# A change to a kernel

A Trainium2 kernel in raw Bass. Each change is traced through the code before it is run; then its result is given, and at the end why.

## The kernel

This version passes the check below. Parts that the changes do not touch are left out, as marked.

~~~python
from contextlib import ExitStack
import concourse.bass as bass
from concourse import mybir
F32 = mybir.dt.float32
BF16 = mybir.dt.bfloat16
F16 = mybir.dt.float16
I32 = mybir.dt.int32
U32 = mybir.dt.uint32
U16 = mybir.dt.uint16
ALU = mybir.AluOpType
ACT = mybir.ActivationFunctionType
AX = mybir.AxisListType
# ... lines 13 to 16 left out
ARENA = 52900
SMALL = 3420
class Handoff:
    def __init__(self, ready, freed, slots, first=0):
        self.ready, self.freed, self.slots, self.first = ready, freed, slots, first
    def after(self, jobs):
        assert jobs % 2 == 0
        return Handoff(self.ready, self.freed, self.slots, self.first + jobs)
    def wait_free(self, pe, q):
        if q >= self.slots:
            p = self.first + q - self.slots
# ... lines 28 to 30 left out
    def wait_filled(self, eng, q):
        eng.wait_ge(self.ready, self.first + q + 1)
    def taken(self, ins, q):
        ins.then_inc(self.freed[q % 2], 1)
    def wait_all_taken(self, eng, n):
        eng.wait_ge(self.freed[0], (self.first + n) // 2)
        eng.wait_ge(self.freed[1], (self.first + n) // 2)
class Chain:
    def __init__(self, eng, sem):
        self.eng, self.sem, self.n = eng, sem, 0
# ... lines 41 to 44 left out
    def wait(self, but=0):
        if self.n > but:
# ... lines 47 to 53 stand in the diff
    T = N // NT
    E = src.shape[0]
    EC = E // T
    H1, C1 = a_src1.shape
    H2, C2 = a_src2.shape
    NH = 12
    DG = 3
    G = -(-N // DG)
    NBK = NT * DG
# ... lines 63 to 68 stand in the diff
    NTM = (2 * N + NE * (P - 1)) // P
    assert T * NT == N and T * EC == E and T <= P and G <= 512 and NTM % 2 == 1
    NG = [(i * G, min(G, N - i * G)) for i in range(DG)]
    with ExitStack() as ctx:
        def sem(name):
            return ctx.enter_context(nc.semaphore(name))
        arena = ctx.enter_context(nc.sbuf_tensor("arena", [P, ARENA], F32))
        ps = [ctx.enter_context(nc.psum_tensor(f"bank{i}", [P, 512], F32)) for i in range(8)]
        def words(off, n, dt=F32):
            v = arena[:, off:off + n]
            return v if dt == F32 else v.bitcast(dt)
        small_at = [0]
        def small(n, dt=F32):
# ... lines 82 to 84 left out
            assert small_at[0] <= SMALL, small_at
# ... lines 86 to 95 left out
        later = small(EC, BF16)
# ... lines 97 to 107 left out
        s1 = small(NT * 8).rearrange("p (t h s a) -> p t h s a", t=NT, h=2, s=2)
# ... lines 109 to 114 left out
        s02 = small(2 * NT).rearrange("p (b t) -> p b t", b=2)
        rec = small(NT)
        slot_i = small(EC, I32)
        edge_v = small(EC, I32)
        bucket_row = small(NCH)
        offs_i = small(NCH, I32)
# ... lines 121 to 125 left out
        D0 = C0 + KD * N
        E0 = D0 + KD * N
        G0 = E0 + 776 * KD
# ... lines 129 to 134 stand in the diff
        mixed_dram = scratch("mixed_rows", [N, D], F32)
        xg_dram = scratch("expert_in", [NTM * P, D], F32)
        yg_dram = scratch("expert_out", [NTM * P, D], F32)
# ... lines 138 to 158 left out
        s_slot = sem("slots_ready")
        s_inval = sem("table_invalid")
        s_invmem = sem("invalid_words")
        s_scat = sem("edges_scattered")
        s_tabin = sem("table_in")
        s_wa = sem("wa_ready")
        s_h1ones = sem("h1_ones")
# ... lines 166 to 171 stand in the diff
        XT = Handoff(sem("banks_filled"), [sem("banks_taken_act"), sem("banks_taken_dve")], 4)
        HH = XT.after(4 * NT)
        xs = words(A0, NT * D).rearrange("p (t d) -> p t d", t=NT)
        rescale = words(B0, N).rearrange("p (t m) -> p t m", t=NT)
        var2 = words(B0 + N, NT)
        std2 = words(B0 + N + NT, NT)
        rstd2 = words(B0 + N + 2 * NT, NT)
        avec = words(F0 + 4 * C1, 2 * D)
        xnT = words(C0, KD * N).rearrange("p (k n) -> p k n", k=KD)
        xmT = words(D0, KD * N).rearrange("p (k n) -> p k n", k=KD)
        w1x = words(E0, 776 * KD).rearrange("p (k h n) -> p k h n", k=KD, h=2)
        h1 = words(F0, 772 * NT).rearrange("p (t h c) -> p t h c", t=NT, h=H1)
        ttr_junk = words(F0, 4 * C1).rearrange("p (b c) -> p b c", b=4)
        g = G0
        onehot = words(g, EC * NBK // 2, BF16).rearrange("p (c b) -> p c b", c=EC)
        g += EC * NBK // 2
        base0 = words(g, EC * NBK // 2, BF16).rearrange("p (c b) -> p c b", c=EC)
        g += EC * NBK // 2
        EC1 = EC - P
        base1 = words(g, EC1 * NBK // 2, BF16).rearrange("p (c b) -> p c b", c=EC1)
        g += EC1 * NBK // 2
        ef = words(g, 6 * EC).rearrange("p (i c) -> p i c", i=6)
        src_i, dst_i, src_f, dst_f, st_f, dg_f = [ef[:, i, :] for i in range(6)]
        g += 6 * EC
# ... lines 196 to 203 left out
        cmpb = words(g, NCH // 2, BF16)
        g += NCH // 2
# ... lines 206 to 236 left out
        counts = counts_flat.rearrange("p (t n) -> p t n", t=NT)
# ... lines 238 to 281 left out
        s_mixout = [sem(f"mix_out{i}") for i in range(2)]
        m = A0 + CW16
        out1_at = m
        out1 = [words(m + h * NT * C1, NT * C1).rearrange("p (t c) -> p t c", t=NT) for h in range(H1)]
        m += H1 * NT * C1
        assert m <= F0
        m = C0
        mask = words(m, NT * N // 2, BF16).rearrange("p (t n) -> p t n", t=NT)
        m += NT * N // 2
        NPT = 3
        lat0 = m
        ptile = words(m, NPT * N).rearrange("p (b n) -> p b n", b=NPT)
        m += NPT * N
        ubuf = words(m, 2 * N).rearrange("p (b n) -> p b n", b=2)
        res0 = m
        m += 2 * N
        tbuf = words(m, 2 * N).rearrange("p (b n) -> p b n", b=2)
        m += 2 * N
        rowbuf = words(m, 3 * N).rearrange("p (b n) -> p b n", b=3)
# ... lines 301 to 313 stand in the diff
        m = F0 + NT * H2 * (C2 + 1)
        out2 = words(m, NT * H2 * C2).rearrange("p (t h c) -> p t h c", t=NT, h=H2)
        m += NT * H2 * C2
        out2T = words(m, H2 * N).rearrange("p (h n) -> p h n", h=H2)
        m += H2 * N
        assert m <= C0
        x2 = words(A0, NT * D).rearrange("p (t d) -> p t d", t=NT)
# ... lines 321 to 336 left out
        s_u = sem("head_u")
        s_t = sem("head_t")
# ... lines 339 to 342 left out
        s_hout = sem("head_out")
        s_h2ones = sem("h2_ones")
        OT = HH.after(2 * NT)
# ... lines 346 to 350 left out
        for first, H in ((0, H1), (H1, H2)):
# ... lines 352 to 354 left out
        def row_no(kind, n):
            return row_order.index((kind, n))
# ... lines 357 to 400 left out
        def route(n, dt=F32):
# ... lines 402 to 404 left out
            assert route_at[0] <= route1, (route_at, route1)
# ... lines 406 to 429 left out
        eend = route(1)
        ecmp = route(NTM, BF16)
# ... lines 432 to 443 stand in the diff
        s_lg = sem("logits_psum")
        s_lgsb = sem("logits_sb")
# ... lines 446 to 497 left out
        def ffn_sync(sp):
            sp.wait_ge(s_hout, NT * (H1 + H2))
# ... lines 500 to 505 left out
            sp.wait_ge(s_zero, 16 * NTM)
# ... lines 507 to 510 left out
            sp.wait_ge(s_fin_taken, 2 * NT)
# ... lines 512 to 524 left out
        def ffn_pool(pool):
# ... lines 526 to 532 left out
            pool.wait_ge(s_zero, 16 * NTM)
# ... lines 534 to 540 left out
            pool.wait_ge(s_yout[0], 16 * (NTM // 2 + 1))
            pool.wait_ge(s_yout[1], 16 * (NTM // 2))
# ... lines 543 to 548 left out
        def ffn_pe(pe):
            pe.wait_ge(s_fin_taken, 2 * NT)
# ... lines 551 to 614 left out
            tp.matmul(ps[7][0:1, 0:NTM], ones_b[0:NE, 0:1], ecmp[0:NE, 0:NTM], start=True, stop=True).then_inc(s_bk, 1)
# ... lines 616 to 678 left out
        def ffn_act(act):
            act.wait_ge(s_stats, 3)
            sc.activation(std[0:T], mv[0:T, :, 1], ACT.Sqrt, bias=epst[0:T]).then_inc(s_std, 1)
# ... lines 682 to 688 left out
            sc.activation(ex2[0:T], ex2[0:T], ACT.Exp).then_inc(s_exout, 1)
            act.wait_ge(s_sgb, 16)
            sc.activation(alpha[0:T], lg[0:T, :, NE], ACT.Sigmoid, bias=sgb[0:T]).then_inc(s_exout, 1)
            def shared_silu(t):
# ... lines 693 to 695 left out
                sc.activation(sg_s[0:T, t % 2], ps[2 * (t % 2)][0:T, 0:HS], ACT.Silu).then_inc(s_ssil, 1)
            def shared_hT(t):
# ... lines 698 to 700 left out
                sc.activation(sg_hT[:, t % 2].rearrange("p k n -> p (k n)"), ps[4 + t % 2][:, 0:KS * T], ACT.Copy).then_inc(s_shTs, 1)
# ... lines 702 to 715 left out
            def tile(j, b):
# ... lines 717 to 719 left out
                for i in range(2):
                    act.wait_ge(s_g, 2 * j + 1 + i)
                    sc.activation(gs[:, b, i * 384:(i + 1) * 384], ps[i][:, 0:384], ACT.Silu).then_inc(s_silu, 1)
# ... lines 723 to 727 left out
                sc.activation(yb[:, b, 0:384], ps[4][:, 0:384], ACT.Copy).then_inc(s_ya, 1)
# ... lines 729 to 736 left out
        def ffn_dve(dve, step, norm_stats):
            stt = dv.scalar_tensor_tensor
            dve.wait_ge(s_fin_taken, 2 * NT)
            norm_stats(x2).then_inc(s_stats, 1)
# ... lines 741 to 752 left out
            dve.wait_ge(s_zero, 16 * NTM)
# ... lines 754 to 781 left out
            dv.tensor_scalar(ecmp[0:NE, 0:NTM], iota[0:NE, 0:NTM], eend[0:NE], None, ALU.is_ge).then_inc(s_cmp, 1)
# ... lines 783 to 793 left out
            dv.tensor_scalar(etile_i[0:1], ps[7][0:1, 0:NTM], float(NE - 1), None, ALU.min).then_inc(s_et, 1)
# ... lines 795 to 815 left out
            def shared_out(t):
                for hf in range(2):
                    dve.wait_ge(s_sdn, 2 * t + hf + 1)
                    cols = x2[0:T, t, hf * 384:(hf + 1) * 384]
                    stt(out=cols, in0=ps[6 + hf][0:T, 0:384], scalar=alpha[0:T, t:t + 1], in1=cols,
# ... lines 821 to 844 left out
            for q in range(2 * NT):
                t, k = q // 2, q % 2
                dve.wait_ge(s_gath[q % NGB], 16 * (q // NGB + 1))
                if k:
# ... lines 849 to 854 stand in the diff
            sp.dma_start(dst_i.bitcast(I32)[0:T], dst.rearrange("(p c) -> p c", p=T)).then_inc(s_edges, 16)
            for g in range(5):
                rows_dma(sp, xs[0:T, 2 * g:2 * g + 2], x_rows[:, 2 * g:2 * g + 2], s_x[g])
            sp.dma_start(avec[:, 0:D], a_src1.rearrange("h c -> (h c)").partition_broadcast(P)).then_inc(s_avec, 16)
# ... lines 859 to 864 stand in the diff
            sp.dma_start(wq[:, :, :], w_qkv[:, 0:D].rearrange("(k p) n -> p k n", p=P)).then_inc(s_wq, 16)
            sp.wait_ge(s_slot, 1)
# ... lines 867 to 869 left out
            sp.wait_ge(s_scat, 16 * EC)
# ... lines 871 to 879 left out
            sp.wait_ge(s_den, KD * DG)
            load_wout(1)
            sp.wait_ge(s_mixT, KD * DG)
            sp.dma_start(w2x[:, :, 0:192], W2.rearrange("(k p) n -> p k n", p=P)).then_inc(s_w2, 16)
            sp.dma_start(avec2[:, 0:192], a_src2.rearrange("h c -> (h c)").partition_broadcast(P)).then_inc(s_w2, 16)
            sp.dma_start(avec2[:, 192:384], a_dst2.rearrange("h c -> (h c)").partition_broadcast(P)).then_inc(s_w2, 16)
            for q in range(2 * NT):
                hf, t = q // NT, q % NT
# ... lines 888 to 893 stand in the diff
                sp.wait_ge(s_mixout[i], 32 * NT)
            sp.wait_ge(s_ptused, NT * (H1 + H2))
            sp.wait_ge(s_t, NT * (H1 + H2))
            sp.wait_ge(s_e, NT * (H1 + H2))
            for t in range(NT):
                if t >= 2:
# ... lines 900 to 905 stand in the diff
            step = Chain(pool, s_pool)
# ... lines 907 to 922 left out
            pl.affine_select(out=later, in_=later, compare_op=ALU.is_ge, fill=0.0, base=-1,
                             pattern=[[1, EC]], channel_multiplier=-1).then_inc(s_const, 1)
# ... lines 925 to 930 left out
            pool.wait_ge(s_slot, 1)
# ... lines 932 to 937 stand in the diff
            def transposes(which):
# ... lines 939 to 971 left out
            def chunk_buckets():
                pe.wait_ge(s_cmp, 1)
                tp.matmul(ps[4][0:1, 64:64 + NCH], ones_b[0:NBK, 0:1], cmpb[0:NBK, 0:NCH], start=True, stop=True).then_inc(s_bk, 1)
# ... lines 975 to 980 left out
            for b in range(NBK):
                ins = tp.matmul(ps[5][0:EC1, b:b + 1], onehot[0:T, P:EC, b], ones_b[0:T, 0:1], start=True, stop=True)
# ... lines 983 to 986 left out
            for t in range(NT):
                for hf in range(2):
                    q = 2 * t + hf
                    HH.wait_free(pe, q)
# ... lines 991 to 993 left out
                    HH.filled(ins)
                if t == 0:
                    edge_counts()
                elif t == 1:
                    edge_starts()
                elif 2 * t - 3 <= RJ:
                    edge_rank(2 * t - 4)
# ... lines 1001 to 1006 stand in the diff
                pe.wait_ge(s_kfeat, 2 * t + 2)
# ... lines 1008 to 1014 left out
            for t in range(NT):
                for hf in range(2):
                    if t >= 1:
                        pe.wait_ge(s_kexp, 2 * (t - 1) + hf + 1)
                    for k in range(KD):
                        ins = tp.matmul(ps[hf][0:T, 0:384], xnT[:, k, t * T:(t + 1) * T],
                                        wkv[:, k, hf * 384:(hf + 1) * 384], start=(k == 0), stop=(k == KD - 1))
                    ins.then_inc(s_kready, 1)
                for hf in range(2):
                    if t >= 1:
                        pe.wait_ge(s_vsb, 2 * (t - 1) + hf + 1)
                    for k in range(KD):
                        ins = tp.matmul(ps[2 + hf][0:T, 0:384], xnT[:, k, t * T:(t + 1) * T],
# ... lines 1028 to 1033 left out
            steps = [(mb, i) for mb in range(KD) for i in range(DG)]
            def attend(s):
                mb, i = steps[s]
                n0, n = NG[i]
# ... lines 1038 to 1042 left out
            def chunk_products(i):
                for j in range(2 * i, min(2 * i + 2, NCH)):
                    pe.wait_ge(s_ohb, j + 1)
                    if j >= 2:
                        pe.wait_ge(s_acc, j - 1)
                    tp.matmul(ps[4 + j % 2][0:T, 0:G], ohs[:, j % 4, 0:T], ohd[:, j % 4, 0:G],
                              start=True, stop=True).then_inc(s_cps, 1)
            pe.wait_ge(s_kexp, 2 * NT)
            pe.wait_ge(s_vsb, 2 * NT)
            pair = 0
            for s, (mb, i) in enumerate(steps):
                n0, n = NG[i]
                if s >= 2:
                    pe.wait_ge(s_qexp, s - 1)
                for k in range(KD):
                    ins = tp.matmul(ps[s % 2][:, 0:n], wq[:, k, mb * P:(mb + 1) * P], xnT[:, k, n0:n0 + n],
                                    start=(k == 0), stop=(k == KD - 1))
# ... lines 1060 to 1074 stand in the diff
                if t == 0:
                    pe.wait_ge(s_wout[hf], 32)
                if q >= 2:
                    pe.wait_ge(s_mixrow, q - 1)
                for k in range(2 * KD):
                    lhs = (xnT if k < KD else mixT)[:, k % KD, t * T:(t + 1) * T]
# ... lines 1081 to 1090 stand in the diff
                pe.wait_ge(s_cf, st + 1)
                if st >= 2:
                    pe.wait_ge(s_mask, 3 * (st - 1))
                for dt in range(NT):
                    bank = ps[(st % 2) * 4 + dt // 4]
                    ins = tp.transpose(bank[0:T, (dt % 4) * T:(dt % 4 + 1) * T],
                                       tbuf[0:T, st % 2, dt * T:(dt + 1) * T], ident[0:T, 0:T])
                ins.then_inc(s_mskT, 1)
            pe.wait_ge(s_mask, 3 * NT)
            def row_to_banks(r):
                pe.wait_ge(s_diag, r + 1)
                for i in range(DG):
                    if r:
                        pe.wait_ge(s_row, 3 * (r - 1) + i + 1)
# ... lines 1105 to 1128 stand in the diff
                    q = 2 * t + hf
                    OT.wait_free(pe, q)
                    c0 = hf * 384
                    for i in range(3):
                        c = c0 + i * P
                        if c // C1 == (c + P - 1) // C1:
                            ins = tp.transpose(ps[q % 4][:, i * T:(i + 1) * T],
                                               out1[c // C1][0:T, t, c % C1:c % C1 + P], ident[0:T, 0:T])
                        else:
                            a, n = c // C1, C1 - c % C1
                            tp.matmul(ps[q % 4][0:n, i * T:(i + 1) * T], out1[a][0:T, t, c % C1:C1], ident[0:T, 0:T],
                                      start=True, stop=True)
                            ins = tp.matmul(ps[q % 4][n:P, i * T:(i + 1) * T], out1[a + 1][0:T, t, 0:P - n],
# ... lines 1142 to 1145 left out
            for t in range(NT):
                H2H.wait_free(pe, t)
                for k in range(KD):
                    ins = tp.matmul(ps[t % 4][0:T, 0:196], out1T[:, k, t * T:(t + 1) * T], w2x[:, k, :],
                                    start=(k == 0), stop=(k == KD - 1))
                H2H.filled(ins)
# ... lines 1152 to 1157 stand in the diff
                for h in range(H2):
                    ins = tp.transpose(ps[t % 4][0:C2, h * T:(h + 1) * T], out2[0:T, t, h, :], ident[0:T, 0:T])
# ... lines 1160 to 1162 left out
            for t in range(NT):
                for hf in range(2):
                    q = 2 * t + hf
                    if q >= 2:
                        pe.wait_ge(s_fin_taken, q - 1)
                    for h in range(H2):
# ... lines 1169 to 1174 stand in the diff
            step = Chain(act, s_act)
            def take_xT(which):
                for t in range(NT):
                    q = (which * NT + t) * 2
                    XT.wait_filled(act, q)
                    if which == 0:
                        XT.taken(sc.activation(xnT[:, 0:3, t * T:(t + 1) * T],
                                               ps[q % 4][:, 0:3 * T].rearrange("p (k n) -> p k n", k=3), ACT.Copy), q)
                    else:
                        for i in range(3):
                            ins = sc.activation(xmT[:, i, t * T:(t + 1) * T], ps[q % 4][:, i * T:(i + 1) * T],
                                                ACT.Identity, scale=gcol[:, i:i + 1], bias=bcol[:, i:i + 1])
# ... lines 1187 to 1190 left out
            act.dma_start(b2col[0:C2], b2.rearrange("(h p) -> p h", p=C2), allow_slow_non_contiguous=True).then_inc(s_b2, 16)
            act.wait_ge(s_const, 10)
            for j in range(NTM):
                act.dma_start(xg_dram[j * P:(j + 1) * P], zeros).then_inc(s_zero, 16)
            act.wait_ge(s_stats, 1)
            sc.activation(std[0:T], mv[0:T, :, 1], ACT.Sqrt, bias=epst[0:T]).then_inc(s_std, 1)
            act.wait_ge(s_stats, 2)
            sc.activation(std2[0:T], var2[0:T], ACT.Sqrt, bias=epst[0:T]).then_inc(s_std, 1)
# ... lines 1199 to 1201 left out
            def take_h1(q):
                t = q // 2
                HH.wait_filled(act, q)
                sc.activation(h1[0:T, t, 0:2, 0:C1], ps[q % 4][0:T, 0:384].rearrange("p (h c) -> p h c", h=2), ACT.Copy)
                HH.taken(sc.activation(s1[0:T, t, 0].rearrange("p s a -> p (s a)"), ps[q % 4][0:T, 384:388], ACT.Copy), q)
# ... lines 1207 to 1212 stand in the diff
                    if 2 * t + hf >= 2:
                        act.wait_ge(s_kfeat, 2 * t + hf - 1)
                    sc.activation(ebuf[0:T, hf, 0:384], ps[hf][0:T, 0:384], ACT.Exp)
                    sc.activation(rbuf[0:T, hf, 0:384], ps[hf][0:T, 0:384], ACT.Relu).then_inc(s_kexp, 1)
            for s in range(KD * DG):
                n = NG[s % DG][1]
                act.wait_ge(s_qpsum, s + 1)
                act.wait_ge(s_kfeat, 2 * NT)
                if s >= 2:
# ... lines 1222 to 1227 stand in the diff
                elif st == 0:
                    act.wait_ge(s_mixrow, 2 * NT)
                    act.wait_ge(s_acc, NCH)
                sc.activation(tbuf[0:T, st % 2], counts[0:T, st, 0:N], ACT.Copy).then_inc(s_cf, 1)
            def copy_row(kind, n):
# ... lines 1233 to 1263 stand in the diff
                for i in range(3):
                    ins = sc.activation(out1T[:, i, t * T:(t + 1) * T], ps[q % 4][:, i * T:(i + 1) * T],
                                        ACT.Identity, bias=b1col[:, i:i + 1])
                OT.taken(ins, q)
            for t in range(0, NT, 2):
                H2H.wait_filled(act, t)
# ... lines 1270 to 1275 stand in the diff
                for h in range(H2):
# ... lines 1277 to 1282 stand in the diff
            step = Chain(dve, s_dve)
            stt = dv.scalar_tensor_tensor
# ... lines 1285 to 1291 left out
            for k in range(2, NT):
                step.wait()
                step(stt(out=st_f[0:T], in0=src_f[0:T], scalar=float(k * T), in1=st_f[0:T], op0=ALU.is_ge, op1=ALU.add))
            for k in range(2, DG):
                step.wait()
                step(stt(out=dg_f[0:T], in0=dst_f[0:T], scalar=float(k * G), in1=dg_f[0:T], op0=ALU.is_ge, op1=ALU.add))
            step.wait()
            step(stt(out=src_f[0:T], in0=st_f[0:T], scalar=-float(T), in1=src_f[0:T], op0=ALU.mult, op1=ALU.add))
            step(stt(out=dst_f[0:T], in0=dg_f[0:T], scalar=-float(G), in1=dst_f[0:T], op0=ALU.mult, op1=ALU.add))
            step(stt(out=st_f[0:T], in0=st_f[0:T], scalar=float(DG), in1=dg_f[0:T], op0=ALU.mult, op1=ALU.add))
            step.wait()
            step(stt(out=src_f[0:T], in0=src_f[0:T], scalar=float(SRS), in1=dst_f[0:T], op0=ALU.mult, op1=ALU.add))
            step.wait()
            dv.tensor_copy(edge_v[0:T], src_f[0:T])
            dv.tensor_tensor(onehot[0:T], iota[0:T, 0:NBK].unsqueeze(1).to_broadcast([T, EC, NBK]),
                             st_f[0:T].unsqueeze(2).to_broadcast([T, EC, NBK]), ALU.is_equal).then_inc(s_oh, 1)
# ... lines 1308 to 1348 left out
            for k in range(KD):
                for h in range(H1):
                    for s in range(2):
                        step.wait(but=3)
# ... lines 1353 to 1375 left out
            def bucket_starts():
# ... lines 1377 to 1380 left out
                dv.tensor_scalar(cmpb[0:NBK, 0:NCH], iota[0:NBK, 0:NCH], junk8[0:NBK, 0:1], None, ALU.is_ge).then_inc(s_cmp, 1)
            def edge_rank(j):
                dve.wait_ge(s_rank, j + 1)
                cs = slice(RC * j, RC * j + RC)
                step.wait(but=1)
# ... lines 1386 to 1390 left out
            def edge_slots():
# ... lines 1392 to 1397 left out
                stt(out=slot_i[0:T], in0=src_i.bitcast(I32)[0:T], scalar=float(NCH), in1=dst_i.bitcast(I32)[0:T],
                    op0=ALU.mult, op1=ALU.add).then_inc(s_slot, 1)
                dve.wait_ge(s_bk, 1)
                dv.tensor_scalar(offs_i[0:1], ps[4][0:1, 64:64 + NCH], float(NBK - 1), float(G), ALU.min, ALU.mult).then_inc(s_offs, 1)
            dve.wait_ge(s_wa, 1)
            dve.wait_ge(s_inval, 16)
            dv.memset(h1[0:T, :, :, C1:C1 + 1], 1.0).then_inc(s_h1ones, 1)
            def take_h1(t):
                q = 2 * t + 1
                HH.wait_filled(dve, q)
                dv.tensor_copy(h1[0:T, t, 2:4, 0:C1], ps[q % 4][0:T, 0:384].rearrange("p (h c) -> p h c", h=2))
                HH.taken(dv.tensor_copy(s1[0:T, t, 1].rearrange("p s a -> p (s a)"), ps[q % 4][0:T, 384:388]), q)
            edge_totals()
            for t in range(NT):
# ... lines 1412 to 1414 left out
                elif t == 1:
                    bucket_starts()
                elif 2 * t - 3 <= RJ:
                    edge_rank(2 * t - 4)
# ... lines 1419 to 1424 stand in the diff
            for t in range(NT):
                for hf in range(2):
# ... lines 1427 to 1429 left out
                    stt(out=kbuf[0:T, t % 2, hf * 384:(hf + 1) * 384], in0=ebuf[0:T, hf, 0:384], scalar=1.0,
# ... lines 1431 to 1450 left out
            def mix_out(s):
                mb, i = s // DG, s % DG
                n0, n = NG[i]
# ... lines 1454 to 1468 left out
            for t in range(NT):
                step(dv.tensor_copy(counts[0:T, t, t * T:(t + 1) * T], ident[0:T, 0:T]))
            step.wait()
            def onehots(j):
                if j >= NCH:
# ... lines 1474 to 1479 left out
            def count_pair(i):
                for j in range(2 * i, min(2 * i + 2, NCH)):
                    off = dve.value_load(offs_i[0:1, j:j + 1], min_val=0, max_val=(NBK - 1) * G)
                    o = counts_flat[0:T, bass.ds(off, G)]
                    dve.wait_ge(s_cps, j + 1)
                    if j:
                        dve.wait_ge(s_acc, j)
                    dv.tensor_tensor(o, o, ps[4 + j % 2][0:T, 0:G], ALU.add).then_inc(s_acc, 1)
                    onehots(j + 2)
            dve.wait_ge(s_offs, 1)
            onehots(0)
            onehots(1)
            pair = 0
            for s in range(KD * DG):
                n = NG[s % DG][1]
                dve.wait_ge(s_qexp, s + 1)
                if s >= 2:
# ... lines 1497 to 1514 stand in the diff
                if q >= 2:
                    dve.wait_ge(s_mixout[q % 2], 32 * (q // 2))
                dv.tensor_tensor(mrow[0:T, q % 2], ps[q % 2][0:T, 0:384],
# ... lines 1518 to 1523 stand in the diff
                for i, (a, n) in enumerate([(0, 4), (4, 4), (8, 2)]):
                    dv.tensor_scalar(mask[0:T, a:a + n, st * T:(st + 1) * T],
                                     ps[(st % 2) * 4 + i][0:T, 0:n * T].rearrange("p (d m) -> p d m", d=n), 0.0, MASKED,
                                     ALU.is_equal, ALU.mult).then_inc(s_mask, 1)
            dve.wait_ge(s_mask, 3 * NT)
            dve.wait_ge(s_w2, 48)
            for k in range(KD):
# ... lines 1531 to 1537 stand in the diff
            step.wait()
            dv.memset(junk8[:, 3:4], 0.0).then_inc(s_wa2, 1)
            dve.wait_ge(s_wa2, 1)
            def heads(H, C, first, score, dest):
                def diag(kind, n, col):
                    r = row_no(kind, n)
                    if r >= 2:
                        dve.wait_ge(s_rowps, 3 * (r - 1))
                    dv.tensor_tensor(diags[0:T, r % 2].rearrange("p (t m) -> p t m", t=NT),
                                     ident[0:T, 0:T].unsqueeze(1).to_broadcast([T, NT, T]),
                                     col.unsqueeze(2).to_broadcast([T, NT, T]), ALU.mult).then_inc(s_diag, 1)
# ... lines 1549 to 1556 stand in the diff
                    step.wait()
                    step(dv.tensor_tensor(zt[0:T], smax[0:T], sdst, ALU.add))
                    step(dv.tensor_scalar(s02[0:T, n % 2], ssrc, SLOPE, None, ALU.mult))
                    step.wait()
                    step(stt(out=mt[0:T], in0=zt[0:T], scalar=SLOPE, in1=zt[0:T], op0=ALU.mult, op1=ALU.max))
                    step.wait()
                    dve.wait_ge(s_diag, row_no("a", n))
                    step(dv.tensor_tensor(arow[0:T], sdst, mt[0:T], ALU.subtract))
                    step(stt(out=brow[0:T], in0=sdst, scalar=SLOPE, in1=mt[0:T], op0=ALU.mult, op1=ALU.subtract))
                    step.wait()
                    diag("a", n, arow[0:T])
                    diag("b", n, brow[0:T])
                def rows_out(n):
                    dve.wait_ge(s_ptused, NT * (n + 1))
                    if n == 0:
                        for i in range(2):
                            dve.wait_ge(s_mixout[i], 32 * NT)
                    else:
                        dve.wait_ge(s_hout, NT * n)
                    for b in range(NT // 2):
                        step(dv.reciprocal(rec[0:T, 2 * b:2 * b + 2],
                                           ps[3 + b][0:T, 0:2 * (C + 1)].rearrange("p (d c) -> p d c", d=2)[:, :, C]))
                    step.wait()
                    for dt in range(NT):
                        dv.tensor_scalar(dest(n - first, dt), ps[3 + dt // 2][0:T, (dt % 2) * (C + 1):(dt % 2) * (C + 1) + C],
                                         rec[0:T, dt:dt + 1], None, ALU.mult).then_inc(s_hout, 1)
                def weigh(n, st):
                    j = n * NT + st
# ... lines 1585 to 1587 left out
                    stt(out=ptile[0:T, j % NPT], in0=tbuf[0:T, j % 2], scalar=1.0, in1=counts[0:T, st, 0:N],
                        op0=ALU.min, op1=ALU.mult).then_inc(s_pt, 1)
# ... lines 1590 to 1602 stand in the diff
                        dve.wait_ge(s_u, j + 1)
                        if st == 0:
# ... lines 1605 to 1620 stand in the diff
                for i in range(3):
                    ins = dv.tensor_scalar(out1T[:, 3 + i, t * T:(t + 1) * T], ps[q % 4][:, i * T:(i + 1) * T],
                                           b1col[:, 3 + i:4 + i], None, ALU.add)
                OT.taken(ins, q)
            dv.memset(h2[0:T, :, :, C2:C2 + 1], 1.0).then_inc(s_h2ones, 1)
            for t in range(1, NT, 2):
                H2H.wait_filled(dve, t)
                dv.tensor_copy(h2[0:T, t, :, 0:C2], ps[t % 4][0:T, 0:192].rearrange("p (h c) -> p h c", h=2))
# ... lines 1629 to 1634 stand in the diff
                for h in range(H2):
                    ins = dv.tensor_scalar(out2T[0:C2, h, t * T:(t + 1) * T], ps[t % 4][0:C2, h * T:(h + 1) * T],
                                           b2col[0:C2, h:h + 1], None, ALU.add)
                O2.taken(ins, t)
            for t in range(NT):
# ... lines 1640 to 1642 left out
                for hf in range(2):
                    q = 2 * t + hf
                    dve.wait_ge(s_fin, q + 1)
                    ins = dv.tensor_tensor(x2[0:T, t, hf * 384:(hf + 1) * 384], ps[q % 2][0:T, 0:384],
                                           mixin[0:T, t % 2, hf * 384:(hf + 1) * 384], ALU.add)
                    ins.then_inc(s_fin_taken, 1)
# ... lines 1649 to 1654 stand in the diff
        'L0_mix_w_proj', 'L0_mix_b_proj', 'L0_ffn_router_w', 'L0_ffn_w_gate', 'L0_ffn_w_up', 'L0_ffn_w_down',
        'L0_ffn_ws_gate', 'L0_ffn_ws_up', 'L0_ffn_ws_down', 'L0_ffn_sg_w', 'L0_ffn_sg_b']
_OUTS = [((1250, 768), 'float32')]
def kernel(**inputs):
# ... lines 1659 to 1664 left out
    for name in _INS:
        a = _np.ascontiguousarray(inputs[name])
        arrays[f"in_{name}_dram"] = a
        args.append(nc.dram_tensor(f"in_{name}_dram", a.shape, _mybir.dt.from_np(a.dtype), kind="ExternalInput").ap())
    for i, (shape, dtype) in enumerate(_OUTS):
        dt = _mybir.dt.from_np(_np.dtype(dtype))
        args.append(nc.dram_tensor(f"out_{i}_dram", shape, dt, kind="ExternalOutput").ap())
# ... lines 1672 to 1675 left out
~~~

## The check

Each version is built for the chip and then run in the instruction-level simulator with its race detector on. The run must end, and the outputs must be finite and agree with the reference within bounds. A version can fail by a data race, a semaphore race, a deadlock, NaN or inf, wrong values, a read of memory that it has not written, or a refusal by the build. The simulator fills memory that was never written with NaN and refuses most reads of bytes that still belong to an earlier tile.

## Change 1, to the kernel above

~~~diff
--- before.py
+++ after.py
@@ -47,7 +47,7 @@
             self.eng.wait_ge(self.sem, self.n - but)
 def gps_layer(nc, x, src, dst, norm_g, norm_b, W1, a_src1, a_dst1, b1, W2, a_src2, a_dst2, b2, Wu, bu,
               w_qkv, w_proj, b_proj, router_w, w_gate, w_up, w_down, ws_gate, ws_up, ws_down, sg_w, sg_b,
-              out):
+              out, upto=99, dbg=None):
     N, D = x.shape
     KD = D // P
     NT = 10
@@ -63,6 +63,7 @@
     CW = DG * G
     NCH = (E + NBK * (P - 1)) // P
     NCH += NCH % 2
+    NPQ = max(0, NCH // 2 - 4 * 2 * NT)
     SRS = 512
     NE = router_w.shape[1]
     HS = ws_gate.shape[1]
@@ -129,6 +130,7 @@
         assert G0 + 6700 <= ARENA
         x_rows = x.rearrange("(t p) d -> p t d", p=T)
         out_rows = out.rearrange("(t p) d -> p t d", p=T)
+        dram = {}
         def scratch(name, shape, dt):
             return nc.dram_tensor(name, shape, dt, kind="Internal").ap()
         edge_table = scratch("edge_table", [P * NCH, 1], I32)
@@ -166,6 +168,7 @@
         s_dve = sem("dve_step")
         s_act = sem("act_step")
         s_pool = sem("pool_step")
+        s_dbg = sem("dbg")
         s_offs = sem("chunk_offsets")
         s_fin_taken = sem("gnn_taken")
         s_zero = sem("slots_zeroed")
@@ -301,13 +304,19 @@
         m += 3 * N
         diags = words(m, 2 * N).rearrange("p (b n) -> p b n", b=2)
         m += 2 * N
-        junk = words(m, N, BF16).rearrange("p (b n) -> p b n", b=2)
-        m += N
+        junk = words(m, N // 2, BF16)
+        m += N // 2
         w2x = words(m, KD * 196).rearrange("p (k n) -> p k n", k=KD)
         m += KD * 196
         avec2 = words(m, 2 * H2 * C2)
         m += 2 * H2 * C2
-        assert m <= ARENA - D, m
+        rowbuf2 = words(m, 2 * N).rearrange("p (b n) -> p b n", b=2)
+        m += 2 * N
+        assert m <= ARENA, m
+        def row_at(kind, n):
+            if kind == "s":
+                return rowbuf[:, 0]
+            return rowbuf2[:, "ab".index(kind)] if n % 2 else rowbuf[:, 1 + "ab".index(kind)]
         out1T = words(lat0, KD * N).rearrange("p (k n) -> p k n", k=KD)
         assert KD * N <= 9 * N
         h2 = words(F0, NT * H2 * (C2 + 1)).rearrange("p (t h c) -> p t h c", t=NT, h=H2)
@@ -432,12 +441,27 @@
         etile = route(NTM)
         etile_i = route(NTM, I32)
         eused_i = route(NE, I32)
+        s_dummy = None
         block = ctx.enter_context(nc.Block())
         tp, dv, sc, pl = nc.tensor, nc.vector, nc.scalar, nc.gpsimd
         rowsplit = [(0, T // 5 * 5 - 5), (T - 5, 5)]
         def rows_dma(q, to, frm, s):
             for a, n in rowsplit:
                 q.dma_start(to[a:a + n], frm[a:a + n]).then_inc(s, 16)
+        dbg_waits, dbg_outs = [], []
+        if upto == 1:
+            HH.wait_all_taken(type("L", (), {"wait_ge": lambda self, s, v: dbg_waits.append((s, v))})(), 2 * NT)
+            dbg_waits += [(s_slot, 1), (s_scat, 16 * EC), (s_offs, 1), (s_zero, 16 * NTM)]
+            dbg_outs += [("d_h1", h1[0:T]), ("d_s1", s1[0:T]), ("d_v", edge_v[0:T]), ("d_offs", offs_i[0:1]), ("d_xnT", xnT)]
+        if upto == 2:
+            dbg_waits += [(s_mixout[0], 320), (s_mixout[1], 320), (s_scat, 16 * EC), (s_zero, 16 * NTM)]
+            dbg_outs += [("d_mix", mixed_dram)]
+        if upto == 3:
+            dbg_waits += [(s_hout, NT * H1), (s_zero, 16 * NTM)]
+            dbg_outs += [("d_cnt", counts[0:T]), ("d_o1", out1[0][0:T]), ("d_o1b", out1[3][0:T])]
+        if upto == 5:
+            dbg_waits += [(s_fin_taken, 2 * NT), (s_zero, 16 * NTM)]
+            dbg_outs += [("d_x2", x2[0:T]), ("d_h2", h2[0:T])]
         s_ws = sem("shared_weights_in")
         s_sgb = sem("sg_bias_in")
         s_xf = sem("xf_ready")
@@ -849,6 +873,14 @@
                     dve.wait_ge(s_comb, q)
                 stt(out=x2[0:T, t], in0=gath[0:T, q % NGB], scalar=gate[0:T, t, k:k + 1], in1=x2[0:T, t],
                     op0=ALU.mult, op1=ALU.add).then_inc(s_comb, 1)
+        def finish_sync(sp):
+            n = 0
+            for s, v in dbg_waits:
+                sp.wait_ge(s, v)
+            for name, ap in dbg_outs:
+                sp.dma_start(dbg[name], ap).then_inc(s_dbg, 16)
+                n += 16
+            sp.wait_ge(s_dbg, n)
         @block.sync
         def _(sp):
             sp.dma_start(src_i.bitcast(I32)[0:T], src.rearrange("(p c) -> p c", p=T)).then_inc(s_edges, 16)
@@ -859,6 +891,9 @@
             sp.dma_start(avec[:, D:2 * D], a_dst1.rearrange("h c -> (h c)").partition_broadcast(P)).then_inc(s_avec, 16)
             for hf in range(2):
                 sp.dma_start(w1x[:, :, hf, 0:384], W1[:, hf * 384:(hf + 1) * 384].rearrange("(k p) n -> p k n", p=P)).then_inc(s_w1, 16)
+            if upto < 2:
+                finish_sync(sp)
+                return
             XT.wait_all_taken(sp, 4 * NT)
             sp.dma_start(wkv[:, :, :], w_qkv[:, D:3 * D].rearrange("(k p) n -> p k n", p=P)).then_inc(s_wkv, 16)
             HH.wait_all_taken(sp, 2 * NT)
@@ -888,6 +923,12 @@
                 sp.wait_ge(s_mixrow, q + 1)
                 rows_dma(sp, mixed_dram.rearrange("(t p) d -> p t d", p=T)[:, t, hf * 384:(hf + 1) * 384],
                          mrow[0:T, q % 2], s_mixout[q % 2])
+            if upto < 3:
+                finish_sync(sp)
+                return
+            if upto < 5:
+                finish_sync(sp)
+                return
             OT.wait_all_taken(sp, 2 * NT)
             sp.dma_start(wub[0:C2], Wu[D:D + H2 * C2].rearrange("(h p) n -> p h n", p=C2)).then_inc(s_wub, 16)
             for i in range(2):
@@ -900,6 +941,9 @@
                     sp.wait_ge(s_resfree, t - 1)
                 rows_dma(sp, mixin[0:T, t % 2], mixed_dram.rearrange("(t p) d -> p t d", p=T)[:, t], s_res[t % 2])
                 rows_dma(sp, xin[0:T, t % 2], x_rows[:, t], s_res[t % 2])
+            if upto < 6:
+                finish_sync(sp)
+                return
             ffn_sync(sp)
         @block.gpsimd
         def _(pool):
@@ -932,6 +976,8 @@
             for c in range(EC):
                 pl.indirect_dma_start(edge_table[:, :], bass.IndirectOffsetOnAxis(ap=slot_i[0:T, c:c + 1], axis=0),
                                       edge_v[0:T, c:c + 1], None).then_inc(s_scat, 16)
+            if upto < 6:
+                return
             ffn_pool(pool)
         @block.tensor
         def _(pe):
@@ -1001,6 +1047,8 @@
                     edge_rank(2 * t - 3)
                 if 2 * t - 2 == RJ:
                     chunk_buckets()
+            if upto < 2:
+                return
             HH.wait_all_taken(pe, 2 * NT)
             pe.wait_ge(s_wkv, 16)
             def kv_accumulate(t):
@@ -1060,15 +1108,12 @@
                 ins.then_inc(s_qpsum, 1)
                 if s == 0:
                     pe.wait_ge(s_kvblk, 1)
-                chunk_products(pair)
-                pair += 1
+                if s >= len(steps) - NPQ:
+                    chunk_products(pair)
+                    pair += 1
                 if s >= 1:
                     attend(s - 1)
-                    chunk_products(pair)
-                    pair += 1
             attend(len(steps) - 1)
-            chunk_products(pair)
-            pair += 1
             pe.wait_ge(s_mixT, len(steps))
             for q in range(2 * NT):
                 hf, t = q // NT, q % NT
@@ -1081,10 +1126,12 @@
                     ins = tp.matmul(ps[q % 2][0:T, 0:384], lhs, wout[hf][:, k, :], start=(k == 0), stop=(k == 2 * KD - 1))
                     if k == 2 * KD - 1:
                         ins.then_inc(s_mixps, 1)
-                    if k % 4 == 3:
+                    if k % 3 == 2:
                         chunk_products(pair)
                         pair += 1
             assert 2 * pair >= NCH
+            if upto < 3:
+                return
             pe.wait_ge(s_mixrow, 2 * NT)
             pe.wait_ge(s_acc, NCH)
             for st in range(NT):
@@ -1105,24 +1152,34 @@
                     tp.matmul(ps[i][:, 0:NG[i][1]], ones[0:T, :], diags[0:T, r % 2, NG[i][0]:NG[i][0] + NG[i][1]],
                               start=True, stop=True).then_inc(s_rowps, 1)
             def heads(layer, H, C, hsrc, first):
-                row_to_banks(row_no("s", first))
-                for n in range(first, first + H):
+                def dst_rows(n):
                     row_to_banks(row_no("a", n))
                     row_to_banks(row_no("b", n))
+                def next_src_row(n):
                     if n + 1 < first + H:
                         row_to_banks(row_no("s", n + 1))
-                    if n:
-                        pe.wait_ge(s_hout, NT * n)
+                row_to_banks(row_no("s", first))
+                dst_rows(first)
+                next_src_row(first)
+                for n in range(first, first + H):
                     for st in range(NT):
                         j = n * NT + st
+                        if st == NT - 1 and n + 1 < first + H:
+                            dst_rows(n + 1)
                         pe.wait_ge(s_pt, j + 1)
+                        if st == 0 and n:
+                            pe.wait_ge(s_hout, NT * n)
                         for dt in range(NT):
                             o = ps[3 + dt // 2][0:T, (dt % 2) * (C + 1):(dt % 2 + 1) * (C + 1)]
                             ins = tp.matmul(o, ptile[0:T, j % NPT, dt * T:(dt + 1) * T], hsrc[0:T, st, n - first, :],
                                             start=(st == 0 and dt % 2 == 0), stop=(st == NT - 1 and dt % 2 == 1),
                                             skip_group_check=True)
                         ins.then_inc(s_ptused, 1)
+                    if n + 1 < first + H:
+                        next_src_row(n + 1)
             heads(1, H1, C1, h1, 0)
+            if upto < 4:
+                return
             pe.wait_ge(s_hout, NT * H1)
             for t in range(NT):
                 for hf in range(2):
@@ -1152,6 +1209,8 @@
             H2H.wait_all_taken(pe, NT)
             pe.wait_ge(s_h2ones, 1)
             heads(2, H2, C2, h2, H1)
+            if upto < 5:
+                return
             pe.wait_ge(s_hout, NT * (H1 + H2))
             for t in range(NT):
                 O2.wait_free(pe, t)
@@ -1169,6 +1228,8 @@
                         ins = tp.matmul(ps[q % 2][0:T, 0:384], out2T[0:C2, h, t * T:(t + 1) * T],
                                         wub[0:C2, h, hf * 384:(hf + 1) * 384], start=(h == 0), stop=(h == H2 - 1))
                     ins.then_inc(s_fin, 1)
+            if upto < 6:
+                return
             ffn_pe(pe)
         @block.scalar
         def _(act):
@@ -1207,6 +1268,8 @@
             act.wait_ge(s_inval, 16)
             for t in range(NT):
                 take_h1(2 * t)
+            if upto < 2:
+                return
             for t in range(NT):
                 for hf in range(2):
                     act.wait_ge(s_kready, 2 * t + hf + 1)
@@ -1222,6 +1285,10 @@
                     act.wait_ge(s_qfeat, s - 1)
                 sc.activation(ebuf[:, s % 2, 0:n], ps[s % 2][:, 0:n], ACT.Exp)
                 sc.activation(rbuf[:, s % 2, 0:n], ps[s % 2][:, 0:n], ACT.Relu).then_inc(s_qexp, 1)
+            if upto < 4:
+                pass
+            if upto < 3:
+                return
             for st in range(NT):
                 if st >= 2:
                     act.wait_ge(s_mskT, st - 1)
@@ -1233,31 +1300,36 @@
                 r = row_no(kind, n)
                 for i in range(DG):
                     act.wait_ge(s_rowps, 3 * r + i + 1)
-                    sc.activation(rowbuf[:, "sab".index(kind), NG[i][0]:NG[i][0] + NG[i][1]], ps[i][:, 0:NG[i][1]],
+                    sc.activation(row_at(kind, n)[:, NG[i][0]:NG[i][0] + NG[i][1]], ps[i][:, 0:NG[i][1]],
                                   ACT.Copy).then_inc(s_row, 1)
             def heads(H, first):
-                copy_row("s", first)
-                for n in range(first, first + H):
-                    if n:
-                        act.wait_ge(s_t, NT * n)
+                def lower(n, st):
+                    j = n * NT + st
+                    if j >= 2:
+                        act.wait_ge(s_t, j - 1)
+                    sc.activation(ubuf[0:T, j % 2], row_at("b", n)[0:T], ACT.Identity, bias=s02[0:T, n % 2, st:st + 1])\
+                        .then_inc(s_u, 1)
+                def rows_for(n):
                     copy_row("a", n)
                     copy_row("b", n)
                     act.wait_ge(s_row, 3 * row_no("b", n) + 3)
-                    def lower(st):
-                        j = n * NT + st
-                        if j >= 2:
-                            act.wait_ge(s_t, j - 1)
-                        sc.activation(ubuf[0:T, j % 2], rowbuf[0:T, 2], ACT.Identity, bias=s02[0:T, n % 2, st:st + 1]).then_inc(s_u, 1)
-                    lower(0)
+                    lower(n, 0)
                     if n + 1 < first + H:
                         copy_row("s", n + 1)
+                copy_row("s", first)
+                rows_for(first)
+                for n in range(first, first + H):
                     for st in range(NT):
                         j = n * NT + st
                         if st + 1 < NT:
-                            lower(st + 1)
+                            lower(n, st + 1)
                         act.wait_ge(s_t, j + 1)
                         sc.activation(tbuf[0:T, j % 2], tbuf[0:T, j % 2], ACT.Exp).then_inc(s_e, 1)
+                    if n + 1 < first + H:
+                        rows_for(n + 1)
             heads(H1, 0)
+            if upto < 4:
+                return
             for t in range(NT):
                 q = 2 * t
                 OT.wait_filled(act, q)
@@ -1270,6 +1342,8 @@
                 sc.activation(h2[0:T, t, :, 0:C2], ps[t % 4][0:T, 0:192].rearrange("p (h c) -> p h c", h=2), ACT.Copy)
                 H2H.taken(sc.activation(s2[0:T, t].rearrange("p s a -> p (s a)"), ps[t % 4][0:T, 192:196], ACT.Copy), t)
             heads(H2, H1)
+            if upto < 5:
+                return
             for t in range(0, NT, 2):
                 O2.wait_filled(act, t)
                 act.wait_ge(s_b2, 16)
@@ -1277,6 +1351,8 @@
                     ins = sc.activation(out2T[0:C2, h, t * T:(t + 1) * T], ps[t % 4][0:C2, h * T:(h + 1) * T],
                                         ACT.Identity, bias=b2col[0:C2, h:h + 1])
                 O2.taken(ins, t)
+            if upto < 6:
+                return
             ffn_act(act)
         @block.vector
         def _(dve):
@@ -1419,6 +1495,8 @@
                     edge_rank(2 * t - 3)
                 if 2 * t - 2 == RJ:
                     edge_slots()
+            if upto < 2:
+                return
             HH.wait_all_taken(dve, 2 * NT)
             step(dv.memset(vbuf[0:T, :, :, P:P + 1], 1.0))
             step.wait()
@@ -1497,18 +1575,15 @@
                     dve.wait_ge(s_den, s - 1)
                 stt(out=qbuf[:, s % 2, 0:n], in0=ebuf[:, s % 2, 0:n], scalar=1.0, in1=rbuf[:, s % 2, 0:n],
                     op0=ALU.min, op1=ALU.add).then_inc(s_qfeat, 1)
-                count_pair(pair)
-                pair += 1
+                if s >= KD * DG - NPQ:
+                    count_pair(pair)
+                    pair += 1
                 if s >= 1:
                     mix_out(s - 1)
-                    count_pair(pair)
-                    pair += 1
             mix_out(KD * DG - 1)
-            count_pair(pair)
-            pair += 1
             for q in range(2 * NT):
                 hf = q // NT
-                for i in range(2):
+                for i in range(3):
                     count_pair(pair)
                     pair += 1
                 dve.wait_ge(s_mixps, q + 1)
@@ -1518,6 +1593,8 @@
                                  biasb[0:T, hf * 384:(hf + 1) * 384], ALU.add).then_inc(s_mixrow, 1)
                 count_pair(pair)
                 pair += 1
+            if upto < 3:
+                return
             dve.wait_ge(s_acc, NCH)
             for st in range(NT):
                 dve.wait_ge(s_mskT, st + 1)
@@ -1531,7 +1608,7 @@
                 for h in range(H2):
                     for s in range(2):
                         step.wait(but=3)
-                        ins = dv.tensor_tensor_reduce(junk[:, s, h * C2:(h + 1) * C2], w2x[:, k, h * C2:(h + 1) * C2],
+                        ins = dv.tensor_tensor_reduce(junk[:, (2 * h + s) * C2:(2 * h + s + 1) * C2], w2x[:, k, h * C2:(h + 1) * C2],
                                                       avec2[:, s * 192 + h * C2:s * 192 + (h + 1) * C2], 1.0, 0.0,
                                                       ALU.mult, ALU.add, w2x[:, k, 192 + 2 * s + h:193 + 2 * s + h])
                         step(ins)
@@ -1549,8 +1626,8 @@
                 def largest(n, dt):
                     if dt == 0:
                         dve.wait_ge(s_row, 3 * row_no("s", n) + 3)
-                    step.wait(but=1)
-                    step(dv.tensor_tensor_reduce(junk[0:T, dt % 2], mask[0:T, dt], rowbuf[0:T, 0], 1.0, -3.0e38,
+                    step.wait()
+                    step(dv.tensor_tensor_reduce(junk[0:T], mask[0:T, dt], rowbuf[0:T, 0], 1.0, -3.0e38,
                                                  ALU.add, ALU.max, smax[0:T, dt:dt + 1]))
                 def dst_rows(n):
                     ssrc, sdst = score(n - first)
@@ -1590,13 +1667,13 @@
                 diag("s", first, score(0)[0])
                 for dt in range(NT):
                     largest(first, dt)
+                def next_src_row(n):
+                    if n + 1 < first + H:
+                        diag("s", n + 1, score(n + 1 - first)[0])
+                dst_rows(first)
+                next_src_row(first)
                 for n in range(first, first + H):
                     more = n + 1 < first + H
-                    dst_rows(n)
-                    if more:
-                        diag("s", n + 1, score(n + 1 - first)[0])
-                    if n > first:
-                        rows_out(n - 1)
                     ssrc = score(n - first)[0]
                     for st in range(NT):
                         j = n * NT + st
@@ -1605,16 +1682,25 @@
                             dve.wait_ge(s_row, 3 * row_no("b", n) + 3)
                         if j >= 2:
                             dve.wait_ge(s_pt, j - 1)
-                        stt(out=tbuf[0:T, j % 2], in0=rowbuf[0:T, 1], scalar=ssrc[:, st:st + 1], in1=ubuf[0:T, j % 2],
+                        stt(out=tbuf[0:T, j % 2], in0=row_at("a", n)[0:T], scalar=ssrc[:, st:st + 1], in1=ubuf[0:T, j % 2],
                             op0=ALU.add, op1=ALU.max).then_inc(s_t, 1)
+                        if st == 0 and n > first:
+                            rows_out(n - 1)
                         if st >= 1:
                             weigh(n, st - 1)
-                        if more:
-                            largest(n + 1, st)
+                        if more and st < NT - 2:
+                            for dt in range(NT * st // (NT - 2), NT * (st + 1) // (NT - 2)):
+                                largest(n + 1, dt)
+                        elif more and st == NT - 2:
+                            dst_rows(n + 1)
                     weigh(n, NT - 1)
+                    if more:
+                        next_src_row(n + 1)
                 rows_out(first + H - 1)
             heads(H1, C1, 0, lambda h: (s1[0:T, :, h // 2, 0, h % 2], s1[0:T, :, h // 2, 1, h % 2]),
                   lambda h, dt: out1[h][0:T, dt])
+            if upto < 4:
+                return
             for t in range(NT):
                 q = 2 * t + 1
                 OT.wait_filled(dve, q)
@@ -1629,6 +1715,8 @@
                 H2H.taken(dv.tensor_copy(s2[0:T, t].rearrange("p s a -> p (s a)"), ps[t % 4][0:T, 192:196]), t)
             H2H.wait_all_taken(dve, NT)
             heads(H2, C2, H1, lambda h: (s2[0:T, :, 0, h], s2[0:T, :, 1, h]), lambda h, dt: out2[0:T, dt, h])
+            if upto < 5:
+                return
             dve.wait_ge(s_b2, 16)
             for t in range(1, NT, 2):
                 O2.wait_filled(dve, t)
@@ -1649,6 +1737,8 @@
                     if hf:
                         dve.wait_ge(s_fin_taken, q + 1)
                 dv.memset(junk8[:, 2:3], 0.0).then_inc(s_resfree, 1)
+            if upto < 6:
+                return
             ffn_dve(dve, step, norm_stats)
 _INS = ['x', 'src', 'dst', 'L0_gnn_norm_g', 'L0_gnn_norm_b', 'L0_gnn_W1', 'L0_gnn_a_src1', 'L0_gnn_a_dst1', 'L0_gnn_b1',
         'L0_gnn_W2', 'L0_gnn_a_src2', 'L0_gnn_a_dst2', 'L0_gnn_b2', 'L0_gnn_Wu', 'L0_gnn_bu', 'L0_mix_w_qkv',
~~~

### Trace

1. Hunks in order.
- Signature: `upto=99, dbg=None`.
- `NPQ` added; `dram`, `s_dbg` and `s_dummy` added.
- `junk` shrinks from N words to N//2; `w2x` and `avec2` slide down; `rowbuf2` (2N words) and `row_at` are added; the assert becomes `m <= ARENA`.
- Debug lists, `finish_sync` and `if upto < k: return` on every engine.
- PE and DVE: chunk products and counts are redistributed over attention and projection.
- PE, ACT and DVE `heads`: rows of head n+1 are prepared inside head n; `s_hout` wait moves; `rows_out` moves; `largest` is regrouped and uses a full `step.wait()`.

2. Do the stubs cut anything off? With the default 99, `upto < 6` and all the others are false, so no engine returns. `dbg_waits` and `dbg_outs` stay empty and `finish_sync` is never called. `ffn_sync`, `ffn_pool`, `ffn_pe`, `ffn_act` and `ffn_dve` still run. This is inactive instrumentation, apart from one unused semaphore.

3. Pair counts. N=1250, T=125, KD=6, so `len(steps)` is 18 and there are 20 projection steps. On PE, `k % 3 == 2` over k=0..11 fires at 2, 5, 8, 11: four per q, 80 in total. DVE has `range(3)` plus one: 80. Attention adds `NPQ = max(0, NCH//2 - 80)` on both sides, with the same s threshold. E is not printed; with E=20000 as an example, NCH=186, NPQ=13, 13+80=93 and 2*93=186. An NPQ above 18 would trip `assert 2 * pair >= NCH`; the old schedule allowed 96 pairs and the new one allows 98, so every passing size still fits.

4. Can products and counts block each other? At q, PE issues pairs p, p+1, p+2 at k=2, 5, 8, then increments `s_mixps` at k=11 before pair p+3. DVE counts p..p+2, waits for `s_mixps` q+1, writes the row, then counts p+3. Pair p+1 on PE needs `s_acc` at j-1, supplied by the count of pair p. `onehots(j + 2)` runs in the count two chunks earlier. At s=5 in the example, PE sends pair 0 after `s_qpsum` 6, and DVE counts it after qfeat 6 and before `mix_out(4)`. `attend(4)` needs `s_qfeat` 5 and `s_mixT` 3, both from earlier DVE work. No cycle is present, and banks 4 and 5 still alternate under `s_acc`.

5. Space. From C0: mask 6250, ptile 3750, ubuf 2500, tbuf 2500, rowbuf 3750, diags 2500 make 21250 words. Then junk 625 gives 21875, w2x 1176 gives 23051, avec2 384 gives 23435, rowbuf2 2500 gives 25935. The printed `assert G0 + 6700 <= ARENA` with G0=C0+19656 forces C0 <= 26544, so m <= 52479 < 52900. In bytes, at most 209916 of 211600. The assert holds.

6. Is junk big enough? 625 words as BF16 are 1250 elements, exactly the N of `mask[0:T, dt]`. In the W2 score loop the largest slice is (2*1+1+1)*96=384. Four disjoint slices with `step.wait(but=3)` give each slice its completed previous user. In `largest`, one junk row is covered by the full `step.wait()`.

7. Does the slide expose something? w2x now covers C0+21875..23051, and C0+21875..22500 was not in the old DMA targets. The DMA is issued after `s_mixT` 18, while the projection and counts still run. What the mixing phase keeps there is in left-out lines 238 to 281, so this stays unjudged. The last D arena words were formerly kept clear by this layout's assert. rowbuf2 reaches them only if C0 > 26197, and its first write is for head 1, after the whole projection.

8. Row numbering. The old PE order was s0; a0 b0 s1; a1 b1 s2. New: s0, a0, b0, s1, then a1 b1 at st=9 of head 0, and s2 after it. The sequence is the same, and DVE's diags follow it. ACT copies in `rows_for` as a, b, then the next s. `row_order` is left out, but the order is unchanged.

9. Deadlock at the head boundary, n=0. At st=8 DVE issues `dst_rows(1)`: diag a1 (r=4) needs `s_rowps` 9 (b0 done), and diag b1 (r=5) needs 12 (s1 done). PE finished both before head 0's loop. DVE then writes t for st=9, after `s_pt` 8 from `weigh(0,7)`, and runs `weigh(0,8)`. PE consumes st=8, then at st=9 does row a1, whose banks ACT freed by copying s1. Row b1 waits for ACT to copy a1, and ACT enters `rows_for(1)` after exp 9, which needs only `s_t` 10. `weigh(0,9)` needs `s_e` 10. DVE's diag s2 (r=6) needs `s_rowps` 15, meaning a1, which PE issues before `pe.wait_ge(s_pt, j + 1)`. Every wait has a source ahead of it.

10. Next head's start. ACT runs `lower(1,0)` after b1 is copied and its own `s_row` wait; `s_t` >= 9 protects ubuf slot 0. DVE writes t(10), then `rows_out(0)` waits for `s_ptused` 10, and PE needs only `s_pt` 10, already issued as `weigh(0,9)`. PE then does s2. Before overwriting banks 3..7 it waits for `s_pt` 11 and `s_hout` 10; `weigh(1,0)` comes after `rows_out(0)` on DVE. Bank reads and writes are therefore separated. Head 4 gets `s_hout` 40 the same way, from layer 1's final `rows_out(3)`.

11. Row buffers. Head 1 uses rowbuf2, head 2 rowbuf 1 and 2. ACT overwrites a parity only after `s_t` of the head between. For `rowbuf[:, 0]`, ACT's copy of s(n+1) follows rowps, which follows diag s(n+1), issued after `dst_rows(n)` whose `step.wait()` closed all `largest(n)` reads. All engines name rows through `row_at`, and DVE's st=0 wait for b covers a too.

12. smax coverage. For st 0..7 the ranges of 10*st//8 are 0, 1, 2, 3-4, 5, 6, 7, 8-9: all ten, before `dst_rows` at st=8. The previous head's smax reads ended in `dst_rows(n)`'s step waits. `s02` alternates by n%2, so head n's bias survives while n+1's is written; its older readers fed `s_u`, already awaited. arow and brow are overwritten after `s_diag` reaches row_no("a", n+1), covering a(n) and b(n).

13. Last head: `more` is false and st=NT-2 does nothing. PE and ACT skip their matching parts. Final `rows_out` is intact, and the residual loads still wait for ptused, t and e at 60.

14. Weighing: counts balance, the rotated schedule has no cycle and the parity buffers are ordered. The riskiest visible access is ACT's early rewrite of `rowbuf[:, 0]`, closed by the `step.wait()` before diag, then `s_diag` and `s_rowps`. The remaining risk is w2x's slide over an unseen mixing buffer, which would be a race. The forecast is a pass.

Verdict before the run: it passes the check (chance of passing: 80 in 100).

### Result

The version passed the check.

## Why change 1 passed

A near version deadlocked:

~~~text
DeadlockException: Deadlock detected!
simulate(): machine quiescent with 48 timeline(s) still parked — deadlock:
  core 0 I-12442: parked on SemWait { wait: SyncWait { sync_type: semaphore, id: 176, ant_name: Some("row_psum"), wait_mode: sem_ge_imm, wait_value: Some(15), wait_reg: None }, receive_overhead_ns: 7 }
  core 0 I-153: parked on SemWait { wait: SyncWait { sync_type: semaphore, id: 140, ant_name: Some("banks_taken_act"), wait_mode: sem_ge_imm, wait_value: Some(40), wait_reg: None }, receive_overhead_ns: 0 }
[cut]
~~~

From that version to this one:

~~~diff
--- before.py
+++ after.py
@@ -1153,16 +1153,18 @@
                               start=True, stop=True).then_inc(s_rowps, 1)
             def heads(layer, H, C, hsrc, first):
-                def rows_for(n):
+                def dst_rows(n):
                     row_to_banks(row_no("a", n))
                     row_to_banks(row_no("b", n))
+                def next_src_row(n):
                     if n + 1 < first + H:
                         row_to_banks(row_no("s", n + 1))
                 row_to_banks(row_no("s", first))
-                rows_for(first)
+                dst_rows(first)
+                next_src_row(first)
                 for n in range(first, first + H):
                     for st in range(NT):
                         j = n * NT + st
                         if st == NT - 1 and n + 1 < first + H:
-                            rows_for(n + 1)
+                            dst_rows(n + 1)
                         pe.wait_ge(s_pt, j + 1)
                         if st == 0 and n:
@@ -1174,4 +1176,6 @@
                                             skip_group_check=True)
                         ins.then_inc(s_ptused, 1)
+                    if n + 1 < first + H:
+                        next_src_row(n + 1)
             heads(1, H1, C1, h1, 0)
             if upto < 4:
@@ -1664,9 +1668,9 @@
                 for dt in range(NT):
                     largest(first, dt)
-                def rows_for(n):
-                    dst_rows(n)
+                def next_src_row(n):
                     if n + 1 < first + H:
                         diag("s", n + 1, score(n + 1 - first)[0])
-                rows_for(first)
+                dst_rows(first)
+                next_src_row(first)
                 for n in range(first, first + H):
                     more = n + 1 < first + H
@@ -1689,6 +1693,8 @@
                                 largest(n + 1, dt)
                         elif more and st == NT - 2:
-                            rows_for(n + 1)
+                            dst_rows(n + 1)
                     weigh(n, NT - 1)
+                    if more:
+                        next_src_row(n + 1)
                 rows_out(first + H - 1)
             heads(H1, C1, 0, lambda h: (s1[0:T, :, h // 2, 0, h % 2], s1[0:T, :, h // 2, 1, h % 2]),
~~~

The place that could break is the rotation of rows around the end of head 0. Row order is s0, a0, b0, s1, a1, b1, s2, so `diag("s", 2)` is row 6. `dve.wait_ge(s_rowps, 3 * (r - 1))` then asks for 15, which is reached only when PE has put a1 in the banks.

In the near version DVE asked at st=8, inside `rows_for(n + 1)`, before `weigh(0, 8)`. PE emits a1 only at `st == NT - 1`, after its st=8 matmuls, which wait for `s_pt` 9 from `weigh(0, 8)`. DVE and PE wait on each other. The message's `row_psum` wait for 15 (I-12442) fits exactly that diag. The `banks_taken_act` wait for 40 is likely SP in `OT.wait_all_taken`, (60 + 20) // 2, downstream.

Here `dst_rows(n + 1)` needs only 9 and 12 at st=8, met before the head loop. `next_src_row(n + 1)` comes after `weigh(n, NT - 1)`, so DVE issues the work PE needs to reach a1 first. PE takes s2 after its st=9 matmuls, matching the DVE order. The rule comes from the code: an in-order engine must not wait for a count whose producer needs work queued behind that wait. The printed message shows the wait for 15; PE's half of the cycle is read from the code.

On a chip. No chip run of this version is shown, and a pass in the simulator leaves that open.

The trace in hindsight. The forecast was right. Step 9 decided it: diag a1 and b1 need 9 and 12, and diag s2 needs 15, supplied by a1 before PE's `s_pt` 10 wait. It did not spell out that diag s2 must follow `weigh(0, 8)`, though steps 8 and 9 trace the order. Step 11 is false in "All engines name rows through `row_at`": `largest` reads `rowbuf[0:T, 0]` directly, the same bytes as `row_at("s", n)`, and PE reads no row buffer. The 80 pairs, the 98-pair ceiling, 25935 words and C0 <= 26544 recount correctly. Step 7 rested on left-out lines; the pass settles for the simulator the doubt about w2x sliding over a mixing buffer. Step 3's E=20000 was an assumed example.

To carry over. When preparation for the next loop trip is moved into the current one on several in-order engines, number the shared rows and check that each wait's producer needs nothing the waiting engine issues later.
